# Filler matmuls between the stages of the attention edge loop on TensorE

A Trainium2 kernel in raw Bass, reviewed for correctness before it was run.

## The reference

~~~python
import numpy as np
import jax
import jax.numpy as jnp
def _softmax(x, axis=-1):
    return jax.nn.softmax(x, axis=axis)
def _gelu(x):
    return jax.nn.gelu(x, approximate=True)
def _silu(x):
    return jax.nn.silu(x)
def _sigmoid(x):
    return jax.nn.sigmoid(x)
def _layernorm(x, axis=-1, eps=1e-05):
    m = jnp.mean(x, axis=axis, keepdims=True)
    v = jnp.var(x, axis=axis, keepdims=True)
    return (x - m) / jnp.sqrt(v + eps)
def _scatter_add(tgt, idx, src, axis=0):
    return tgt.at[idx].add(src)
def _segment_sum(src, seg, n):
    return jax.ops.segment_sum(src, seg, n)
kernel_name = 'mk_gnn_preln_d4_gnn_r32_1f10a5'
def setup_inputs(seed: int=0):
    np.random.seed(seed)
    _w = jnp.asarray
    def _rec_inputs():
        import jax
        import jax.numpy as jnp
        _gk = jax.random.key(seed)
        x = -0.0005121 + 1.001 * jax.random.normal(jax.random.fold_in(_gk, 1), (3125, 32), jnp.float32)
        _s = jax.random.randint(jax.random.fold_in(_gk, 2), (25000,), 0, 3125, jnp.int32)
        _d = jax.random.randint(jax.random.fold_in(_gk, 3), (25000,), 0, 3125, jnp.int32)
        _loop = jnp.arange(3125, dtype=jnp.int32)
        src = jnp.concatenate([_s, _d, _loop])
        dst = jnp.concatenate([_d, _s, _loop])
        _o = jnp.argsort(dst, stable=True)
        src = src[_o]
        dst = dst[_o]
        edge_attr_16 = 0.000196303 + 1.00016 * jax.random.normal(jax.random.fold_in(_gk, 12), (53125, 16), jnp.float32)
        edge_type_20 = jax.random.randint(jax.random.fold_in(_gk, 14), (53125,), 0, 20, jnp.int32)
        return (x, src, dst, edge_attr_16, edge_type_20)
    x, src, dst, edge_attr_16, edge_type_20 = _rec_inputs()
    def _L0_gnn_setup():
        import jax, jax.numpy as jnp
        import numpy as np
        N = 3125
        E = 50000
        R = 20
        B = 8
        F_IN = 32
        H = 32
        F_OUT = 32
        def _rel_layer(x, src, dst, etypes, V, a, w_loop, bias, activation=None):
            W = jnp.einsum('rb,bio->rio', a, V)
            seg = dst.astype(jnp.int32) * R + etypes.astype(jnp.int32)
            agg = jax.ops.segment_sum(x[src], seg, num_segments=N * R)
            agg = agg.reshape(N, R, -1)
            h = jnp.einsum('nri,rio->no', agg, W) + x @ w_loop + bias
            if activation is not None:
                h = activation(h)
            return h
        key = jax.random.key(seed)
        ks = jax.random.split(key, 10)
        s = 1.0 / np.sqrt(F_IN)
        return {'x': jax.random.normal(ks[0], (N, F_IN), dtype=jnp.float32), 'src': jax.random.randint(ks[1], (E,), 0, N, dtype=jnp.int32), 'dst': jax.random.randint(ks[2], (E,), 0, N, dtype=jnp.int32), 'etypes': jax.random.randint(ks[3], (E,), 0, R, dtype=jnp.int32), 'V1': jax.random.normal(ks[4], (B, F_IN, H), dtype=jnp.float32) * s, 'a1': jax.random.normal(ks[5], (R, B), dtype=jnp.float32) * s, 'loop1': jax.random.normal(ks[6], (F_IN, H), dtype=jnp.float32) * s, 'b1': jnp.zeros((H,), dtype=jnp.float32), 'V2': jax.random.normal(ks[7], (B, H, F_OUT), dtype=jnp.float32) * s, 'a2': jax.random.normal(ks[8], (R, B), dtype=jnp.float32) * s, 'loop2': jax.random.normal(ks[9], (H, F_OUT), dtype=jnp.float32) * s, 'b2': jnp.zeros((F_OUT,), dtype=jnp.float32)}
    _L0_gnn_all = _L0_gnn_setup()
    _L0_gnn_in = {k: v for k, v in _L0_gnn_all.items() if k in ('V1', 'a1', 'loop1', 'b1', 'V2', 'a2', 'loop2', 'b2')}
    del _L0_gnn_all
    def _L1_gnn_setup():
        import jax, jax.numpy as jnp
        import numpy as np
        N_NODES = 50000
        N_EDGES = 50000
        D_FEAT = 32
        key = jax.random.key(seed)
        kx, ke = jax.random.split(key)
        x = jax.random.normal(kx, (N_NODES, D_FEAT), dtype=jnp.float32)
        edge_index = jax.random.randint(ke, (2, N_EDGES), 0, N_NODES, dtype=jnp.int64)
        return {'x': x, 'edge_index': edge_index, 'num_nodes': N_NODES}
    _L1_gnn_all = _L1_gnn_setup()
    _L1_gnn_in = {k: v for k, v in _L1_gnn_all.items() if k in ()}
    del _L1_gnn_all
    def _L2_gnn_setup():
        import jax, jax.numpy as jnp
        import numpy as np
        N_NODES = 50000
        N_EDGES = 50000
        D_NODE = 32
        D_EDGE = 16
        H = 64
        F_OUT = 32
        N_OUT = 32
        def _mlp_params(key, d_in, d_h, d_out):
            k1, k2 = jax.random.split(key)
            s1 = 1.0 / np.sqrt(d_in)
            s2 = 1.0 / np.sqrt(d_h)
            return (jax.random.uniform(k1, (d_in, d_h), jnp.float32, -s1, s1), jnp.zeros((d_h,), jnp.float32), jax.random.uniform(k2, (d_h, d_out), jnp.float32, -s2, s2), jnp.zeros((d_out,), jnp.float32))
        def _mlp(h, W1, b1, W2, b2):
            return jax.nn.relu(jax.nn.relu(h @ W1 + b1) @ W2 + b2)
        key = jax.random.key(seed)
        kx, ke, ka, kf, kb, kn = jax.random.split(key, 6)
        x = jax.random.normal(kx, (N_NODES, D_NODE), jnp.float32)
        edge_index = jax.random.randint(ke, (2, N_EDGES), 0, N_NODES, jnp.int64)
        edge_attr = jax.random.normal(ka, (N_EDGES, D_EDGE), jnp.float32)
        d_flow_in = 2 * D_NODE + D_EDGE
        W1f, b1f, W2f, b2f = _mlp_params(kf, d_flow_in, H, F_OUT)
        W1b, b1b, W2b, b2b = _mlp_params(kb, d_flow_in, H, F_OUT)
        W1n, b1n, W2n, b2n = _mlp_params(kn, 2 * F_OUT, H, N_OUT)
        return dict(x=x, edge_index=edge_index, edge_attr=edge_attr, W1f=W1f, b1f=b1f, W2f=W2f, b2f=b2f, W1b=W1b, b1b=b1b, W2b=W2b, b2b=b2b, W1n=W1n, b1n=b1n, W2n=W2n, b2n=b2n)
    _L2_gnn_all = _L2_gnn_setup()
    _L2_gnn_in = {k: v for k, v in _L2_gnn_all.items() if k in ('W1f', 'b1f', 'W2f', 'b2f', 'W1b', 'b1b', 'W2b', 'b2b', 'W1n', 'b1n', 'W2n', 'b2n')}
    del _L2_gnn_all
    def _L3_gnn_setup():
        import jax, jax.numpy as jnp
        import numpy as np
        N_NODES = 3125
        N_EDGES = 100000
        D_IN = 32
        N_HEADS = 4
        D_HEAD = 8
        key = jax.random.key(seed)
        k1, k2, k3, k4, k5, k6, k7 = jax.random.split(key, 7)
        scale = 1.0 / np.sqrt(D_IN)
        x = jax.random.normal(k1, (N_NODES, D_IN), dtype=jnp.float32)
        Wq = jax.random.normal(k2, (D_IN, N_HEADS * D_HEAD), dtype=jnp.float32) * scale
        Wk = jax.random.normal(k3, (D_IN, N_HEADS * D_HEAD), dtype=jnp.float32) * scale
        Wv = jax.random.normal(k4, (D_IN, N_HEADS * D_HEAD), dtype=jnp.float32) * scale
        Wo = jax.random.normal(k5, (N_HEADS * D_HEAD, D_IN), dtype=jnp.float32) * scale
        src = jax.random.randint(k6, (N_EDGES,), 0, N_NODES)
        dst = jax.random.randint(k7, (N_EDGES,), 0, N_NODES)
        edge_index = jnp.stack([src, dst], axis=0).astype(jnp.int64)
        return {'x': x, 'Wq': Wq, 'Wk': Wk, 'Wv': Wv, 'Wo': Wo, 'edge_index': edge_index}
    _L3_gnn_all = _L3_gnn_setup()
    _L3_gnn_in = {k: v for k, v in _L3_gnn_all.items() if k in ('Wq', 'Wk', 'Wv', 'Wo')}
    del _L3_gnn_all
    return {'x': x, 'src': src, 'dst': dst, 'edge_attr_16': edge_attr_16, 'edge_type_20': edge_type_20, 'L0_gnn_V1': _L0_gnn_in['V1'], 'L0_gnn_a1': _L0_gnn_in['a1'], 'L0_gnn_loop1': _L0_gnn_in['loop1'], 'L0_gnn_b1': _L0_gnn_in['b1'], 'L0_gnn_V2': _L0_gnn_in['V2'], 'L0_gnn_a2': _L0_gnn_in['a2'], 'L0_gnn_loop2': _L0_gnn_in['loop2'], 'L0_gnn_b2': _L0_gnn_in['b2'], 'L2_gnn_W1f': _L2_gnn_in['W1f'], 'L2_gnn_b1f': _L2_gnn_in['b1f'], 'L2_gnn_W2f': _L2_gnn_in['W2f'], 'L2_gnn_b2f': _L2_gnn_in['b2f'], 'L2_gnn_W1b': _L2_gnn_in['W1b'], 'L2_gnn_b1b': _L2_gnn_in['b1b'], 'L2_gnn_W2b': _L2_gnn_in['W2b'], 'L2_gnn_b2b': _L2_gnn_in['b2b'], 'L2_gnn_W1n': _L2_gnn_in['W1n'], 'L2_gnn_b1n': _L2_gnn_in['b1n'], 'L2_gnn_W2n': _L2_gnn_in['W2n'], 'L2_gnn_b2n': _L2_gnn_in['b2n'], 'L3_gnn_Wq': _L3_gnn_in['Wq'], 'L3_gnn_Wk': _L3_gnn_in['Wk'], 'L3_gnn_Wv': _L3_gnn_in['Wv'], 'L3_gnn_Wo': _L3_gnn_in['Wo']}
def reference(x, src, dst, edge_attr_16, edge_type_20, L0_gnn_V1, L0_gnn_a1, L0_gnn_loop1, L0_gnn_b1, L0_gnn_V2, L0_gnn_a2, L0_gnn_loop2, L0_gnn_b2, L2_gnn_W1f, L2_gnn_b1f, L2_gnn_W2f, L2_gnn_b2f, L2_gnn_W1b, L2_gnn_b1b, L2_gnn_W2b, L2_gnn_b2b, L2_gnn_W1n, L2_gnn_b1n, L2_gnn_W2n, L2_gnn_b2n, L3_gnn_Wq, L3_gnn_Wk, L3_gnn_Wv, L3_gnn_Wo):
    import jax
    import jax.numpy as jnp
    def _L0_gnn_ref(x, src, dst, etypes, V1, a1, loop1, b1, V2, a2, loop2, b2):
        import jax, jax.numpy as jnp
        import numpy as np
        N = 3125
        E = 50000
        R = 20
        B = 8
        F_IN = 32
        H = 32
        F_OUT = 32
        def _rel_layer(x, src, dst, etypes, V, a, w_loop, bias, activation=None):
            W = jnp.einsum('rb,bio->rio', a, V)
            seg = dst.astype(jnp.int32) * R + etypes.astype(jnp.int32)
            agg = jax.ops.segment_sum(x[src], seg, num_segments=N * R)
            agg = agg.reshape(N, R, -1)
            h = jnp.einsum('nri,rio->no', agg, W) + x @ w_loop + bias
            if activation is not None:
                h = activation(h)
            return h
        h = _rel_layer(x, src, dst, etypes, V1, a1, loop1, b1, activation=jax.nn.relu)
        h = _rel_layer(h, src, dst, etypes, V2, a2, loop2, b2, activation=None)
        return h
    def _L1_gnn_ref(x, edge_index, num_nodes):
        import jax, jax.numpy as jnp
        import numpy as np
        N_NODES = 50000
        N_EDGES = 50000
        D_FEAT = 32
        src = edge_index[0]
        dst = edge_index[1]
        msgs = x[src]
        out = jax.ops.segment_sum(msgs, dst, num_segments=num_nodes)
        return out
    def _L2_gnn_ref(x, edge_index, edge_attr, W1f, b1f, W2f, b2f, W1b, b1b, W2b, b2b, W1n, b1n, W2n, b2n):
        import jax, jax.numpy as jnp
        import numpy as np
        N_NODES = 50000
        N_EDGES = 50000
        D_NODE = 32
        D_EDGE = 16
        H = 64
        F_OUT = 32
        N_OUT = 32
        def _mlp_params(key, d_in, d_h, d_out):
            k1, k2 = jax.random.split(key)
            s1 = 1.0 / np.sqrt(d_in)
            s2 = 1.0 / np.sqrt(d_h)
            return (jax.random.uniform(k1, (d_in, d_h), jnp.float32, -s1, s1), jnp.zeros((d_h,), jnp.float32), jax.random.uniform(k2, (d_h, d_out), jnp.float32, -s2, s2), jnp.zeros((d_out,), jnp.float32))
        def _mlp(h, W1, b1, W2, b2):
            return jax.nn.relu(jax.nn.relu(h @ W1 + b1) @ W2 + b2)
        past, future = (edge_index[0], edge_index[1])
        x_past = x[past]
        x_future = x[future]
        fwd_in = jnp.concatenate([x_future, x_past, edge_attr], axis=1)
        flow_fwd = _mlp(fwd_in, W1f, b1f, W2f, b2f)
        fwd_agg = jax.ops.segment_sum(flow_fwd, future, num_segments=x.shape[0])
        bwd_in = jnp.concatenate([x_past, x_future, edge_attr], axis=1)
        flow_bwd = _mlp(bwd_in, W1b, b1b, W2b, b2b)
        bwd_agg = jax.ops.segment_sum(flow_bwd, past, num_segments=x.shape[0])
        flow_total = jnp.concatenate([fwd_agg, bwd_agg], axis=1)
        return _mlp(flow_total, W1n, b1n, W2n, b2n)
    def _L3_gnn_ref(x, Wq, Wk, Wv, Wo, edge_index):
        import jax, jax.numpy as jnp
        import numpy as np
        N_NODES = 3125
        N_EDGES = 100000
        D_IN = 32
        N_HEADS = 4
        D_HEAD = 8
        N = x.shape[0]
        src, dst = (edge_index[0], edge_index[1])
        q = (x @ Wq).reshape(N, N_HEADS, D_HEAD)
        k = (x @ Wk).reshape(N, N_HEADS, D_HEAD)
        v = (x @ Wv).reshape(N, N_HEADS, D_HEAD)
        inv_sqrt_d = jnp.asarray(1.0 / np.sqrt(D_HEAD), dtype=x.dtype)
        scores = jnp.einsum('ehd,ehd->eh', q[dst], k[src]) * inv_sqrt_d
        m = jax.ops.segment_max(scores, dst, num_segments=N)
        m = jnp.where(jnp.isfinite(m), m, jnp.zeros_like(m))
        e = jnp.exp(scores - m[dst])
        denom = jax.ops.segment_sum(e, dst, num_segments=N)
        msg = jax.ops.segment_sum(e[:, :, None] * v[src], dst, num_segments=N)
        attn_out = msg / jnp.maximum(denom, 1e-16)[:, :, None]
        out = attn_out.reshape(N, N_HEADS * D_HEAD) @ Wo
        return x + out
    edge_index = jnp.stack([src, dst])
    h = jnp.maximum(_layernorm(x, axis=-1), 0.0)
    x = x + _L0_gnn_ref(h, src, dst, edge_type_20, L0_gnn_V1, L0_gnn_a1, L0_gnn_loop1, L0_gnn_b1, L0_gnn_V2, L0_gnn_a2, L0_gnn_loop2, L0_gnn_b2)
    h = jnp.maximum(_layernorm(x, axis=-1), 0.0)
    x = x + _L1_gnn_ref(h, edge_index, 3125)
    h = jnp.maximum(_layernorm(x, axis=-1), 0.0)
    x = x + _L2_gnn_ref(h, edge_index, edge_attr_16, L2_gnn_W1f, L2_gnn_b1f, L2_gnn_W2f, L2_gnn_b2f, L2_gnn_W1b, L2_gnn_b1b, L2_gnn_W2b, L2_gnn_b2b, L2_gnn_W1n, L2_gnn_b1n, L2_gnn_W2n, L2_gnn_b2n)
    h = jnp.maximum(_layernorm(x, axis=-1), 0.0)
    x = x + _L3_gnn_ref(h, L3_gnn_Wq, L3_gnn_Wk, L3_gnn_Wv, L3_gnn_Wo, edge_index)
    return x
_drawn_inputs = setup_inputs
def setup_inputs(seed=0):
    import zlib
    import numpy as np
    out = dict(_drawn_inputs(seed))
    spreads = {'L0_gnn_b1': (0.0, 0.383),
     'L0_gnn_b2': (0.0, 0.636),
     'L2_gnn_b1f': (0.0, 0.8),
     'L2_gnn_b2f': (0.0, 2.0),
     'L2_gnn_b1b': (0.0, 0.8),
     'L2_gnn_b2b': (0.0, 0.744),
     'L2_gnn_b1n': (0.0, 2.0),
     'L2_gnn_b2n': (0.0, 2.0)}
    factors = {'edge_attr_16': 8.0,
     'L2_gnn_W1f': 4.17,
     'L2_gnn_W2f': 4.681,
     'L2_gnn_W1b': 5.384,
     'L2_gnn_W2b': 3.431,
     'L3_gnn_Wq': 59.58,
     'L3_gnn_Wk': 59.673}
    for name, (base, spread) in spreads.items():
        noise = np.random.default_rng([zlib.crc32(name.encode()), seed]).standard_normal(out[name].shape)
        drawn = base * np.exp(spread * noise) if base else spread * noise
        out[name] = jnp.asarray(drawn.astype(out[name].dtype))
    for name, factor in factors.items():
        out[name] = (out[name] * factor).astype(out[name].dtype)
    return out
~~~

## The kernel before

This version passed the check below.

Parts that the change does not touch are left out, as marked.

~~~python
from contextlib import ExitStack
import concourse.bass as bass
from concourse import mybir
ALU = mybir.AluOpType
ACT = mybir.ActivationFunctionType
F32 = mybir.dt.float32
BF16 = mybir.dt.bfloat16
F16 = mybir.dt.float16
I32 = mybir.dt.int32
U32 = mybir.dt.uint32
AX_X = mybir.AxisListType.X
P = 128
N = 3125
E = 53125
R = 20
NBASIS = 8
F = 32
FE = 16
HID = 64
HEADS, DH = 4, 8
LN_EPS = 1e-5
NB = (N + P - 1) // P
NP_ = NB * P
LAST = N - (NB - 1) * P
EP, EC = 125, 425
assert EP * EC == E
G = 8
BUFS = 5
T = ((E - NB) // P + NB + BUFS * G - 1) // (BUFS * G) * (BUFS * G)
ROUNDS = T // G // BUFS
ONE, DSTL, SRC, TYPE, REC = FE, FE + 1, FE + 2, FE + 3, FE + 4
SG = 5
SB = 5
assert EC % (SG * SB) == 0
QJ = (NB // 4) * P + LAST
NEG = -1.0e30
OW = F + HEADS
BANK = 512
# ... lines 39 to 67 left out
def build(nc, a, out):
    ctx = ExitStack()
    def sb(stack, name, shape, dt=F32):
        return stack.enter_context(nc.sbuf_tensor(name, shape, dt))
    def ps(stack, name, shape, dt=F32):
        return stack.enter_context(nc.psum_tensor(name, shape, dt))
    taken = []
    def sem(stack, name):
        taken.append(stack.enter_context(nc.semaphore(name)))
# ... lines 77 to 88 left out
    with ctx:
        d = {
            "sorted": nc.dram_tensor("sorted_edges", (T * P, REC), F32, kind="Internal").ap(),
            "messages": nc.dram_tensor("message_table", (NP_ * R, F), F32, kind="Internal").ap(),
            "nodes": nc.dram_tensor("node_table", (NP_, F), F32, kind="Internal").ap(),
            "src_rows": nc.dram_tensor("source_rows", (T, P), F16, kind="Internal").ap(),
            "kv": nc.dram_tensor("kv_table", (NP_, 2 * F), F32, kind="Internal").ap(),
        }
        s = {
            "ident": sb(ctx, "ident", [P, P]),
            "identb": sb(ctx, "identb", [P, P], BF16),
            "iota": sb(ctx, "iota", [P, P]),
            "iotab": sb(ctx, "iota_bf16", [P, P], BF16),
# ... lines 102 to 114 left out
        s["moved"] = {name: [ctx.enter_context(nc.semaphore(f"{name}_moved{b}")) for b in range(BUFS)]
# ... lines 116 to 133 left out
def sort_edges(nc, a, s, d, sb, ps, sem):
    with ExitStack() as st:
# ... lines 136 to 142 left out
        with ExitStack() as st2:
# ... lines 144 to 170 left out
            with nc.Block() as block:
# ... lines 172 to 185 left out
                def _(pool):
                    pool.memset(s["ident"][:], 0.0).then_inc(consts, 1)
                    pool.memset(s["identb"][:], 0.0).then_inc(consts, 1)
                    pool.memset(s["ones"][:], 1.0).then_inc(consts, 1)
                    pool.memset(below[:], 0.0).then_inc(consts, 1)
                    pool.iota(s["iota"][:], pattern=[[1, P]], base=0, channel_multiplier=0,
                              allow_small_or_imprecise_dtypes=True).then_inc(consts, 1)
                    pool.iota(s["iotab"][:], pattern=[[1, P]], base=0, channel_multiplier=0,
                              allow_small_or_imprecise_dtypes=True).then_inc(consts, 1)
                    pool.iota(tno, pattern=[[1, T]], base=0, channel_multiplier=0,
                              allow_small_or_imprecise_dtypes=True).then_inc(consts, 1)
                    pool.wait_ge(consts, 7)
                    for m in (s["ident"], s["identb"]):
                        pool.affine_select(out=m[:], in_=m[:], compare_op=ALU.not_equal, fill=1.0, base=0,
                                           pattern=[[-1, P]], channel_multiplier=1).then_inc(consts, 1)
# ... lines 201 to 265 left out
                def _(pe):
                    pe.wait_ge(consts, 10)
                    pe.wait_ge(counts_ready, 1)
                    pe.matmul(pcnt[:, 0:NB], s["ones"][0:EP, :], cnt[:], start=True, stop=True)
                    pe.matmul(pcnt[:, NB:2 * NB], below[0:EP, :], cnt[:], start=False, stop=True,
                              skip_group_check=True).then_inc(counts_ready, 1)
                    pe.wait_ge(cols, 1)
                    pe.matmul(pcol[0:NB, 0:1], upto[0:1, :], s["ones"][0:1, 0:1], start=True, stop=True)\
                        .then_inc(cols, 1)
                    pe.wait_ge(tmap, 1)
                    pe.matmul(pdb[0:1, 0:T], s["ones"][0:NB, 0:1], past, start=True, stop=True)\
                        .then_inc(tmap, 1)
        with ExitStack() as st2:
# ... lines 279 to 285 left out
            with nc.Block() as block:
# ... lines 287 to 300 left out
                AHEAD = 3
# ... lines 302 to 384 left out
TURNS = (NB + 3) // 4
def relation_weights(a, sb, sem, st, layer):
    V = sb(st, f"basis{layer}", [F, NBASIS, F])
    coef = sb(st, f"coef{layer}", [F, R * NBASIS])
    W = sb(st, f"w_rel{layer}", [F, R, F])
# ... lines 390 to 408 left out
def table_stage(nc, a, s, d, sb, ps, sem, st, layer, W, w_ready):
# ... lines 410 to 453 left out
    def pe_part(pe):
# ... lines 455 to 458 left out
        for b in range(NB):
# ... lines 460 to 462 left out
            for j in range(2):
                last = pe.matmul(py[b % 2][j][:, 0:half], s["hT"][0:F, b * P:(b + 1) * P],
                                 w2[:, j * half:(j + 1) * half], start=True, stop=True)
            last.then_inc(made, 1)
    return {"sp": sp_part, "dve": dve_part, "act": act_part, "pe": pe_part}
def add_up_pass(nc, s, sb, ps, sem, name, table, index, init, finish):
    with ExitStack() as st:
# ... lines 470 to 476 left out
        with nc.Block() as block:
# ... lines 478 to 502 left out
            def _(pe):
# ... lines 504 to 506 left out
                with pe.Fori(0, ROUNDS) as i:
                    for b in range(BUFS):
# ... lines 509 to 512 left out
                        for t in range(G):
                            col = pe.snap(regs[t], min_val=0, max_val=(NB - 1) * F)
                            last = pe.matmul(acc[:, bass.ds(col, F)], hot[b][:, t, :], rows[b][:, t, :],
                                             start=False, stop=True, skip_group_check=True)
                        last.then_inc(used, 1)
            if "sp" in parts:
                block.sync(parts["sp"])
        finish(st, acc)
def clear_acc(pe, s, zeros, banks):
    for bank in banks:
        pe.matmul(bank, s["ones"][0:1, :], zeros[0:1, :], start=True, stop=True, skip_group_check=True)
def relational_layers(nc, a, s, d, sb, ps, sem):
    def layer(k, after, load=None, **more):
        with ExitStack() as st0:
            loop = sb(st0, f"w_loop{k}", [F + 1, F])
            loop_in = sem(st0, f"loop_in{k}")
            def init(st, acc):
# ... lines 530 to 535 left out
                def pe_part(pe):
                    pe.wait_ge(loop_in, 32)
                    for b in range(NB):
                        pe.matmul(acc[:, b * F:(b + 1) * F], s["hT"][:, b * P:(b + 1) * P], loop[:],
                                  start=(b * F % BANK == 0), stop=True, skip_group_check=True)
                return {"sp": sp_part, "pe": pe_part, **more}
            add_up_pass(nc, s, sb, ps, sem, f"rel{k}", d["messages"], s["idx_msg"], init, after)
# ... lines 543 to 580 left out
def sum_layer(nc, a, s, d, sb, ps, sem, more):
# ... lines 582 to 584 left out
    GT = G - PT
    MIDDLE = NP_ // 2
    chunks = (T + P - 1) // P
    with ExitStack() as st:
# ... lines 589 to 595 left out
        with ExitStack() as st2:
            pt = ps(st2, "p_sum_source", [P, BANK])
            with nc.Block() as block:
                @block.gpsimd
                def _(pool):
                    pool.iota(node[:], pattern=[[P, NB]], base=-MIDDLE, channel_multiplier=1,
                              allow_small_or_imprecise_dtypes=True).then_inc(numbered, 1)
                @block.vector
                def _(dve):
# ... lines 605 to 629 left out
        with ExitStack() as st2:
# ... lines 631 to 644 left out
            with nc.Block() as block:
# ... lines 646 to 696 left out
                def _(pe):
# ... lines 698 to 702 left out
                    with pe.Fori(0, rounds) as i:
                        for b in range(bufs):
# ... lines 705 to 715 left out
                            for t in range(GT):
                                col = pe.snap(regs[t], min_val=0, max_val=(NB - 1) * F)
                                pe.matmul(acc[:, bass.ds(col, F)], hot[b][:, t, :], rows[b][:, t, :],
                                          start=False, stop=True, skip_group_check=True)
                            pe.wait_ge(pick_taken, g + 1)
                            for t in range(PT):
                                col = pe.snap(regs[GT + t], min_val=0, max_val=(NB - 1) * F)
                                for k in range(3):
                                    last = pe.matmul(acc[:, bass.ds(col, F)], hotb[b][:, t, :],
                                                     picked[b % 2][:, (3 * t + k) * F:(3 * t + k + 1) * F],
                                                     start=False, stop=True, skip_group_check=True)
                            last.then_inc(used, 1)
            residual_norm(nc, s, d, sb, ps, sem, "b", acc)
def to_row(ap):
    return ap.rearrange("(z f) -> z f", z=1)
XW = 2 * F + FE + 1
def flow_front(nc, a, s, sb, sem, st):
# ... lines 733 to 786 left out
    def pool_part(pool):
        pool.iota(f["iotaj"][:], pattern=[[1, QJ]], base=0, channel_multiplier=0,
                  allow_small_or_imprecise_dtypes=True).then_inc(const, 1)
    return f, {"sp": sp_part, "dve": dve_part, "pool": pool_part}
def flow_layer(nc, a, s, d, sb, ps, sem, front):
    G = 4
    rounds = T // G // BUFS
    stage = stages(rounds)
    with ExitStack() as st:
# ... lines 796 to 800 left out
        with ExitStack() as st2:
            ibuf = [sb(st2, f"flow_index{b}", [P, G], U32) for b in range(BUFS)]
            hot = [sb(st2, f"flow_onehot{b}", [P, G, P], BF16) for b in range(BUFS)]
            X = [sb(st2, f"flow_x{b}", [P, G, XW]) for b in range(BUFS)]
            OT = sb(st2, "flow_onehot_turned", [P, G, P], BF16)
            hpart = sb(st2, "flow_h_parts", [P, 3, NB * F])
            XT = sb(st2, "flow_x_turned", [XW, G * P])
            H = sb(st2, "flow_hidden", [2 * HID, G * P])
            M = [sb(st2, f"flow_messages{b}", [P, 3, G, 2 * F]) for b in range(BUFS)]
            S = [sb(st2, f"flow_by_q{b}", [P, G, 3, 4 * F], BF16) for b in range(BUFS)]
            J = [sb(st2, f"flow_onehot_j{b}", [P, G, QJ], BF16) for b in range(BUFS)]
            pOT = ps(st2, "p_onehot_turned", [P, 2 * BANK], BF16)
            pXT = ps(st2, "p_x_turned", [P, BANK])
            pH = ps(st2, "p_hidden", [P, BANK])
            pQ = ps(st2, "p_dst_rows", [P, BANK])
            (h_parts, vs, indexed, hot_ready, used, go, ot_done, ot_copied, q_done, q_copied, ea_copied, xt_done,
             xt_copied, h_done, hid_ready, m_done, ms, msg_ready, m_taken) = (
# ... lines 818 to 822 left out
            with nc.Block() as block:
# ... lines 824 to 835 left out
                def _(dve):
# ... lines 837 to 839 left out
                    MS = 3
# ... lines 841 to 876 left out
                def _(act):
# ... lines 878 to 886 left out
                    def destinations(i, g, b):
                        act.wait_ge(q_done, g + 1)
                        act.copy(X[b][:, :, F:2 * F], pQ[:, 0:G * F].rearrange("p (t f) -> p t f", f=F))\
                            .then_inc(q_copied, 1)
                    def inputs(i, g, b):
# ... lines 892 to 901 left out
                def _(pe):
# ... lines 903 to 905 left out
                    def turn_onehots(i, g, b):
                        pe.wait_ge(hot_ready, g + 1)
                        for t in range(G):
                            last = pe.transpose(pOT[:, t * P:(t + 1) * P], hot[b][:, t, :], s["identb"][:])
                        last.then_inc(ot_done, 1)
                    def pick_destinations(i, g, b, products):
# ... lines 912 to 914 left out
                        for n in products:
                            t, k = divmod(n, 3)
                            last = pe.matmul(pQ[:, t * F:(t + 1) * F], OT[:, t, :],
                                             top(hpart[:])[:, k, bass.ds(col(b, t), F)], start=(k == 0), stop=(k == 2))
                        if products[-1] == 3 * G - 1:
# ... lines 920 to 927 left out
                    def first_products(i, g, b):
                        pe.wait_ge(xt_copied, g + 1)
                        pe.wait_ge(m_taken, g + 1)
                        pe.matmul(pH[:], W1[:], XT[:], start=True, stop=True).then_inc(h_done, 1)
                    def second_products(i, g, b):
                        pe.wait_ge(hid_ready, g + 1)
                        for t in range(G):
                            last = pe.matmul(pH[:, 2 * t * F:2 * (t + 1) * F], H[:, t * P:(t + 1) * P], W2[:],
                                             start=True, stop=True)
                        last.then_inc(m_done, 1)
                    def add_up(i, g, b, products):
                        if products[0] == 0:
                            pe.wait_ge(msg_ready, g + 1)
                        for n in products:
                            t, k = divmod(n, 3)
                            pe.matmul(accF[:, bass.ds(col(b, t), F)], hot[b][:, t, :], top(M[b][:])[:, k, t, 0:F],
                                      start=False, stop=True, skip_group_check=True)
                            for lo, hi in ((0, BANK), (BANK, QJ)):
                                last = pe.matmul(accB[:, lo:hi], S[b][:, t, k, :],
                                                 J[b][:, t, lo:hi], start=False, stop=True, skip_group_check=True)
                        if products[-1] == 3 * G - 1:
                            last.then_inc(used, 1)
# ... lines 950 to 966 left out
        with ExitStack() as st2:
            FT = [sb(st2, f"flow_total_turned{i}", [2 * F, 4 * P]) for i in range(2)]
            HT = sb(st2, "node_hidden", [HID + 1, TURNS * 4 * P])
# ... lines 970 to 975 left out
            with nc.Block() as block:
# ... lines 977 to 1009 left out
                def _(pe):
# ... lines 1011 to 1025 left out
                    for c in range(TURNS):
# ... lines 1027 to 1032 left out
                        pe.matmul(po[0:HID, (c % 2) * BANK:(c % 2) * BANK + n], Wn1[:], FT[c % 2][:, 0:n],
                                  start=True, stop=True).then_inc(h_done, 1)
                    pe.wait_ge(h_ready, TURNS)
                    pe.wait_ge(x_ready, 1)
                    for b in range(NB):
                        last = pe.matmul(po[:, b * F:(b + 1) * F], HT[:, b * P:(b + 1) * P], Wn2[:],
                                         start=True, stop=True)
                    last.then_inc(o_done, 1)
def attention_layer(nc, a, s, d, out, sb, ps, sem):
    with ExitStack() as st:
# ... lines 1043 to 1045 left out
        O = sb(st, "tile_sums", [P, T, OW])
# ... lines 1047 to 1049 left out
        with ExitStack() as st2:
# ... lines 1051 to 1058 left out
            with nc.Block() as block:
# ... lines 1060 to 1094 left out
                def _(pe):
# ... lines 1096 to 1098 left out
                    for c in range(TURNS):
# ... lines 1100 to 1102 left out
                        for b in range(4 * c, min(4 * c + 4, NB)):
                            last = pe.matmul(pp[c % 2][:, 3 * F * (b % 4):3 * F * (b % 4 + 1)],
                                             s["hT"][0:F, b * P:(b + 1) * P], Wp[:], start=True, stop=True)
                        last.then_inc(q_done, 1)
        with ExitStack() as st2:
            PR = 4
            ibuf = [sb(st2, f"att_index{b}", [P, G], U32) for b in range(BUFS)]
            hot = [sb(st2, f"att_onehot{b}", [P, G, P], BF16) for b in range(BUFS)]
            KV = [sb(st2, f"att_kv_rows{b}", [P, G, 2 * F]) for b in range(BUFS)]
            OT = [sb(st2, f"att_onehot_turned{b}", [P, G, P], BF16) for b in range(BUFS)]
# ... lines 1113 to 1119 left out
            pOT = ps(st2, "p_att_onehot", [P, 2 * BANK], BF16)
            pQ = ps(st2, "p_att_rows", [P, BANK])
            pP = ps(st2, "p_att_parts", [P, 2 * BANK], BF16)
            pR = [ps(st2, f"p_att_scores{t}", [P, BANK]) for t in range(PR)]
# ... lines 1124 to 1134 left out
            with nc.Block() as block:
# ... lines 1136 to 1147 left out
                def _(dve):
                    VS = 3
# ... lines 1150 to 1157 left out
                    def scores(i, g, b):
                        v = Steps(dve, vs, g * VS)
                        dve.wait_ge(gathered[b], i * (16 * G) + 16 * G)
                        dve.wait_ge(q_done, g + 1)
                        v.done(dve.tensor_tensor(prod[:], pQ[:, 0:G * F].rearrange("p (t f) -> p t f", f=F),
                                                 KV[b][:, :, 0:F], ALU.mult))
                        v.done(dve.tensor_reduce(sc[b][:, 0].rearrange("p t h -> p (t h)"),
                                                 prod[:].rearrange("p t (h e) -> p (t h) e", e=DH), AX_X, ALU.add))
                        split_parts(dve, v, sc[b][:]).then_inc(parts_ready, 1)
                        assert v.count == VS
                    def maxima(i, g, b, tiles):
                        if tiles[0] == 0:
                            dve.wait_ge(max_kept, g + 1)
                        for t in tiles:
                            dve.wait_ge(score_done, g * G + t + 1)
                            dve.tensor_reduce(tm[b][:, 0, t, :], pR[t % PR][:].rearrange("p (h e) -> p h e", h=HEADS),
                                              AX_X, ALU.max).then_inc(max_ready, 1)
                    def maxima_parts(i, g, b):
                        dve.wait_ge(max_ready, g * G + G + PR)
                        split_parts(dve, Steps(dve, ts, g), tm[b][:]).then_inc(tparts_ready, 1)
                    def gaps(i, g, b):
                        dve.wait_ge(rows_done, g + 1)
                        dve.tensor_tensor(gap[:], sc[b][:, 0], pO[:, 0:G * HEADS].rearrange("p (t h) -> p t h", h=HEADS),
                                          ALU.subtract).then_inc(gap_ready, 1)
                    def messages(i, g, b):
                        dve.wait_ge(e_ready, g + 1)
                        v = Steps(dve, mst, g * 2)
                        v.done(dve.tensor_tensor(msg[b][:, 0, :, 0:F].rearrange("p t (h e) -> p t h e", e=DH),
                                                 KV[b][:, :, F:2 * F].rearrange("p t (h e) -> p t h e", e=DH),
                                                 msg[b][:, 0, :, F:OW].unsqueeze(3).to_broadcast([P, G, HEADS, DH]),
                                                 ALU.mult))
                        split_parts(dve, v, msg[b][:]).then_inc(mparts_ready, 1)
                    def step(i, k):
                        stage(indices, i, k, 0)
                        stage(maxima, i, k, 2, range(0, G // 2))
                        stage(gaps, i, k, 3)
                        stage(onehots, i, k, 0)
                        stage(messages, i, k, 3)
                        stage(scores, i, k, 1)
                        stage(maxima, i, k, 2, range(G // 2, G))
                        stage(maxima_parts, i, k, 2)
                    pipeline(dve, ROUNDS, step, 3)
                @block.scalar
                def _(act):
                    def masks(i, g, b):
                        act.wait_ge(ot_done, g + 1)
                        flat = lambda x: x[:].rearrange("p t e -> p (t e)")
                        act.copy(flat(OT[b]), pOT[:]).then_inc(ot_copied, 1)
                        act.activation(flat(away[b]), pOT[:], ACT.Identity, scale=-NEG, bias=negb[:, 0:1])\
                            .then_inc(ot_copied, 1)
                    def parts(i, g, b):
                        act.wait_ge(parts_turned, g + 1)
                        act.copy(partT[b][:], pP[0:3 * G * HEADS, 0:P]).then_inc(parts_copied, 1)
                    def exponentials(i, g, b):
                        act.wait_ge(gap_ready, g + 1)
                        act.activation(msg[b][:, 0, :, F:OW], gap[:], ACT.Exp).then_inc(e_ready, 1)
                    def keep_maxima(i, g, b):
                        act.wait_ge(max_ready, g * G + G + PR)
                        act.copy(tmax[:, bass.ds(g * G, G), :], tm[b][:, 0]).then_inc(max_kept, 1)
                    def keep_sums(i, g, b):
                        act.wait_ge(o_done, g + 1 + BUFS)
                        act.copy(O[:, bass.ds(g * G, G), :].rearrange("p t w -> p (t w)"), pO[:, 0:G * OW])\
                            .then_inc(o_copied, 1)
                    act.sem_inc(max_kept, BUFS)
                    def step(i, k):
                        stage(exponentials, i, k, 3)
                        stage(masks, i, k, 0)
                        stage(parts, i, k, 1)
                        stage(keep_sums, i, k, 3)
                        stage(keep_maxima, i, k, 2)
                    pipeline(act, ROUNDS, step, 3)
                @block.tensor
                def _(pe):
                    regs = [pe.alloc_register(f"att_col{t}") for t in range(G)]
                    def turn_onehots(i, g, b):
                        pe.wait_ge(hot_ready, g + 1)
                        for t in range(G):
                            last = pe.transpose(pOT[:, t * P:(t + 1) * P], hot[b][:, t, :], s["identb"][:])
                        last.then_inc(ot_done, 1)
                    def load_columns(i, g, b):
                        pe.load(regs, s["dcol"][0:1, 0, bass.ds(g * G, G)])
                    def pick_q(i, g, b, tiles):
                        if tiles[0] == 0:
                            pe.wait_ge(ot_copied, g * 2 + 2)
                        for t in tiles:
                            c = pe.snap(regs[t], min_val=0, max_val=(NB - 1) * F)
                            for k in range(3):
                                last = pe.matmul(pQ[:, t * F:(t + 1) * F], OT[b][:, t, :], top(q[:])[:, k, bass.ds(c, F)],
                                                 start=(k == 0), stop=(k == 2))
                        if tiles[-1] == G - 1:
                            last.then_inc(q_done, 1)
                    def turn_parts(i, g, b):
                        pe.wait_ge(parts_ready, g + 1)
                        pe.sem_inc(go_pe, 1)
                        pe.transpose(pP[0:3 * G * HEADS, 0:P], top(sc[b][:].rearrange("p k t h -> p (k t h)")),
                                     s["identb"][:]).then_inc(parts_turned, 1)
                    def masked_scores(i, g, b, t):
                        if t == 0:
                            pe.wait_ge(parts_copied, g + 1)
                        pe.wait_ge(max_ready, g * G + t + 1)
                        r = pR[t % PR][:].rearrange("p (h e) -> p h e", h=HEADS)
                        pe.matmul(r, s["identb"][:], away[b][:, t, :].unsqueeze(1).to_broadcast([P, HEADS, P]),
                                  start=True, stop=False, skip_group_check=True)
                        for h in range(HEADS):
                            last = pe.matmul(r[:, h, :], pick[:, t * HEADS + h, :], partT[b][:],
                                             start=False, stop=True, skip_group_check=True)
                        last.then_inc(score_done, 1)
                    def pick_maxima(i, g, b):
                        pe.wait_ge(tparts_ready, g + 1)
                        pe.wait_ge(o_copied, g + 1)
                        for t in range(G):
                            for k in range(3):
                                last = pe.matmul(pO[:, t * HEADS:(t + 1) * HEADS], OT[b][:, t, :],
                                                 top(tm[b][:])[:, k, t, :], start=(k == 0), stop=(k == 2))
                        last.then_inc(rows_done, 1)
                    def add_up(i, g, b):
                        pe.wait_ge(mparts_ready, g + 1)
                        for t in range(G):
                            for k in range(3):
                                last = pe.matmul(pO[:, t * OW:(t + 1) * OW], hot[b][:, t, :], top(msg[b][:])[:, k, t, :],
                                                 start=(k == 0), stop=(k == 2))
                        last.then_inc(o_done, 1)
                    pe.sem_inc(o_done, BUFS)
                    pe.sem_inc(o_copied, 1)
                    pe.sem_inc(max_ready, PR)
                    def step(i, k):
                        for t in range(G // 2):
                            stage(masked_scores, i, k, 2, t)
                            if t == G // 2 - 1:
                                stage(pick_maxima, i, k, 3)
                            stage(pick_q, i, k, 1, (2 * t, 2 * t + 1))
                        for t in range(G // 2, G):
                            stage(masked_scores, i, k, 2, t)
                            if t == G // 2 + 1:
                                stage(turn_onehots, i, k, 0)
                        stage(add_up, i, k, 3)
                        stage(turn_parts, i, k, 1)
                        stage(load_columns, i, k, 0)
                    pipeline(pe, ROUNDS, step, 3)
        with ExitStack() as st2:
            begin = sb(st2, "block_begins", [P, T])
            end = sb(st2, "block_ends", [P, T])
            dblk = sb(st2, "tile_blocks", [1, T + 1])
            edge = sb(st2, "block_edges", [1, 2 * T])
            m1 = sb(st2, "max_so_far", [P, HEADS, T])
            m2 = sb(st2, "max_of_block", [P, HEADS, T])
            w = sb(st2, "tile_weight", [P, T, HEADS])
            den = sb(st2, "softmax_sum", [P, NB, HEADS])
            att = sb(st2, "attended", [P, NB, F])
            aT = sb(st2, "attended_turned", [F, NP_])
            keep = sb(st2, "block_goes_on", [P, T])
            anyt = sb(st2, "any_tile_rows", [P, NB])
            a3 = sb(st2, "block_sums", [P, NB, OW])
            pa = ps(st2, "p_any_tile", [P, BANK])
            pt = [ps(st2, f"p_att_t{i}", [P, BANK]) for i in range(2)]
            po = ps(st2, "p_att_out", [P, 2 * BANK])
            vs, e_ready, rep, gap, wexp, att_ready, turned, taken, o_done, x_ready, x_out = (
                sem(st2, f"join_{n}") for n in ("steps", "edges_ready", "replicated", "gap_ready", "exp_ready",
                                                "att_ready", "turned", "taken", "out_done",
                                                "x_ready", "x_out"))
            O4 = O[:, :, 0:F].rearrange("p t (h e) -> p t h e", e=DH)
            with nc.Block() as block:
                @block.vector
                def _(dve):
                    v = Steps(dve, vs)
                    v.done(dve.tensor_tensor(s["x"][:], s["x"][:], s["h"][:], ALU.add))
                    v.done(dve.tensor_copy(dblk[:, 0:T], s["dcol"][:, 1, :]))
                    v.done(dve.memset(edge[:], NEG))
                    v.done(dve.tensor_tensor(edge[:, 1:T], dblk[:, 1:T], dblk[:, 0:T - 1], ALU.not_equal))
                    v.done(dve.tensor_scalar(edge[:, 1:T], edge[:, 1:T], NEG, None, ALU.mult))
                    dve.tensor_copy(edge[:, T:2 * T - 1], edge[:, 1:T]).then_inc(e_ready, 1)
                    dve.wait_ge(rep, 1)
                    v.done(dve.tensor_copy(begin[:], po[:, 0:T]))
                    v.done(dve.tensor_copy(end[:], po[:, BANK:BANK + T]))
                    v.done(dve.tensor_scalar(keep[:], begin[:], 0.0, None, ALU.is_equal))
                    v.done(dve.tensor_copy(anyt[:], pa[:, 0:NB]))
                    for h in range(HEADS):
                        last = dve.tensor_tensor_scan(m1[:, h, :], begin[:], tmax[:, :, h], 2 * NEG, ALU.add, ALU.max)
                    v.done(last)
                    for h in range(HEADS):
                        last = dve.tensor_tensor_scan(m2[:, h, ::-1], end[:, ::-1], m1[:, h, ::-1], 2 * NEG,
                                                      ALU.add, ALU.max)
                    v.done(last)
                    dve.tensor_tensor(w[:], tmax[:], m2[:].rearrange("p h t -> p t h"), ALU.subtract).then_inc(gap, 1)
                    dve.wait_ge(wexp, 1)
                    for lo in range(0, T, T // 2):
                        sl = slice(lo, lo + T // 2)
                        dve.tensor_tensor(O4[:, sl], O4[:, sl], w[:, sl].unsqueeze(3)
                                          .to_broadcast([P, T // 2, HEADS, DH]), ALU.mult)
                        v.done(dve.tensor_tensor(O[:, sl, F:OW], O[:, sl, F:OW], w[:, sl], ALU.mult))
                    for c in range(OW):
                        last = dve.tensor_tensor_scan(O[:, :, c], keep[:], O[:, :, c], 0.0, ALU.mult, ALU.add)
                    v.done(last)
                    regs = [dve.alloc_register(f"last_tile{r}") for r in range(NB)]
                    dve.load(regs, s["last_tile"][:])
                    flat = O[:].rearrange("p t w -> p (t w)")
                    for b in range(NB):
                        at = dve.snap(regs[b], min_val=0, max_val=(T - 1) * OW)
                        last = dve.tensor_scalar(a3[:, b, :], flat[:, bass.ds(at, OW)], anyt[:, b:b + 1], None, ALU.mult)
                    v.done(last)
                    v.done(dve.tensor_scalar(den[:], a3[:, :, F:OW], 1.0e-16, None, ALU.max))
                    v.done(dve.reciprocal(den[:], den[:]))
                    dve.tensor_tensor(att[:].rearrange("p b (h e) -> p b h e", e=DH),
                                      a3[:, :, 0:F].rearrange("p b (h e) -> p b h e", e=DH),
                                      den[:].unsqueeze(3).to_broadcast([P, NB, HEADS, DH]), ALU.mult)\
                        .then_inc(att_ready, 1)
                    for c in range(TURNS):
                        n = min(4, NB - 4 * c) * P
                        dve.wait_ge(turned, c + 1)
                        dve.tensor_copy(aT[:, 4 * P * c:4 * P * c + n], pt[c % 2][0:F, 0:n]).then_inc(taken, 1)
                    dve.wait_ge(o_done, 1)
                    dve.tensor_tensor(s["x"][:], po[:, 0:NB * F], s["x"][:], ALU.add).then_inc(x_ready, 1)
                @block.scalar
                def _(act):
                    act.wait_ge(gap, 1)
                    act.activation(w[:], w[:], ACT.Exp).then_inc(wexp, 1)
                @block.tensor
                def _(pe):
                    pe.wait_ge(e_ready, 1)
                    pe.matmul(pa[:, 0:NB], s["ones"][0:1, :], s["any_tile"][:], start=True, stop=True)
                    pe.matmul(po[:, 0:T], s["ones"][0:1, :], edge[:, 0:T], start=True, stop=True)
                    pe.matmul(po[:, BANK:BANK + T], s["ones"][0:1, :], edge[:, T:2 * T], start=True, stop=True)\
                        .then_inc(rep, 1)
                    pe.wait_ge(att_ready, 1)
                    for c in range(TURNS):
                        if c >= 2:
                            pe.wait_ge(taken, c - 1)
                        for b in range(4 * c, min(4 * c + 4, NB)):
                            last = pe.transpose(pt[c % 2][0:F, (b % 4) * P:(b % 4 + 1) * P], att[:, b, :],
                                                s["ident"][:])
                        last.then_inc(turned, 1)
                    pe.wait_ge(taken, TURNS)
                    for b in range(NB):
                        last = pe.matmul(po[:, b * F:(b + 1) * F], aT[:, b * P:(b + 1) * P], Wo[:],
                                         start=True, stop=True)
                    last.then_inc(o_done, 1)
                @block.sync
                def _(sp):
                    sp.wait_ge(x_ready, 1)
                    sp.dma_start(out[0:(NB - 1) * P, :].rearrange("(b p) f -> p b f", p=P),
                                 s["x"][:, 0:(NB - 1) * F].rearrange("p (b f) -> p b f", f=F)).then_inc(x_out, 16)
                    sp.dma_start(out[(NB - 1) * P:N, :], s["x"][0:LAST, (NB - 1) * F:NB * F]).then_inc(x_out, 16)
                    sp.wait_ge(x_out, 32)
_INS = ["x", "src", "dst", "edge_attr_16", "edge_type_20",
        "L0_gnn_V1", "L0_gnn_a1", "L0_gnn_loop1", "L0_gnn_b1", "L0_gnn_V2", "L0_gnn_a2", "L0_gnn_loop2", "L0_gnn_b2",
        "L2_gnn_W1f", "L2_gnn_b1f", "L2_gnn_W2f", "L2_gnn_b2f", "L2_gnn_W1b", "L2_gnn_b1b", "L2_gnn_W2b", "L2_gnn_b2b",
        "L2_gnn_W1n", "L2_gnn_b1n", "L2_gnn_W2n", "L2_gnn_b2n",
        "L3_gnn_Wq", "L3_gnn_Wk", "L3_gnn_Wv", "L3_gnn_Wo"]
def kernel(**inputs):
    import numpy as np
    import concourse.bacc as bacc
    from concourse.bass_utils import run_bass_kernel_spmd
    nc = bacc.Bacc("TRN2", target_bir_lowering=False, num_devices=1)
    arrays, aps = {}, {}
    for name in _INS:
        array = np.ascontiguousarray(inputs[name])
        arrays[f"in_{name}"] = array
        aps[name] = nc.dram_tensor(f"in_{name}", array.shape, mybir.dt.from_np(array.dtype), kind="ExternalInput").ap()
    out = nc.dram_tensor("out_x", (N, F), F32, kind="ExternalOutput").ap()
# ... lines 1417 to 1419 left out
~~~

## The change

The attention edge loop leaves TensorE waiting between its score, pick and transpose stages, and an idle array falls back to its slow clock. The change issues a small bf16 matmul before and after every masked-score tile, so that the array stays active. The filler multiplies the identity by a slice of `q` that is already resident, and writes to the upper half of the `pQ` bank, whose columns no stage uses. It needs no semaphore, and the results stay as they were.

~~~diff
--- before.py
+++ after.py
@@ -1276,19 +1276,26 @@
                             for k in range(3):
                                 last = pe.matmul(pO[:, t * OW:(t + 1) * OW], hot[b][:, t, :], top(msg[b][:])[:, k, t, :],
                                                  start=(k == 0), stop=(k == 2))
                         last.then_inc(o_done, 1)
+                    def stay_busy():
+                        pe.matmul(pQ[:, BANK // 2:BANK], s["identb"][:], q[:, 0, 0:BANK // 4].bitcast(BF16),
+                                  start=True, stop=True, skip_group_check=True)
                     pe.sem_inc(o_done, BUFS)
                     pe.sem_inc(o_copied, 1)
                     pe.sem_inc(max_ready, PR)
                     def step(i, k):
                         for t in range(G // 2):
+                            stay_busy()
                             stage(masked_scores, i, k, 2, t)
+                            stay_busy()
                             if t == G // 2 - 1:
                                 stage(pick_maxima, i, k, 3)
                             stage(pick_q, i, k, 1, (2 * t, 2 * t + 1))
                         for t in range(G // 2, G):
+                            stay_busy()
                             stage(masked_scores, i, k, 2, t)
+                            stay_busy()
                             if t == G // 2 + 1:
                                 stage(turn_onehots, i, k, 0)
                         stage(add_up, i, k, 3)
                         stage(turn_parts, i, k, 1)
~~~

## The check

The check is the build for the chip, then a run in the instruction-level simulator with its race detector on. The run must end, and the outputs must be finite and agree with the reference within bounds. The ways it can end:

A. it passes
B. a data race: two accesses to the same memory (SBUF, PSUM or DRAM) that nothing orders, a PSUM bank conflict among them
C. a semaphore race: a wait that different increments can meet, or an increment or clear that is not ordered with a wait and can change what the wait sees
D. deadlock or hang: instructions wait on each other for ever, whether the build finds the cycle, the simulator stops, or the run times out
E. NaN or inf turns up in an output or on the way
F. wrong values: finite, but they differ from the reference by more than the check allows
G. a read of memory that was never written or still holds another tile's data, or an access out of bounds
H. the build refuses the kernel: no space, an operand or instruction that the hardware rules do not allow, or a check of the builder such as low-precision accumulation
I. the chip stops the program with an error

## The review, before the run

**Filler operand values (least trust).** The moving operand is `q[:, 0, 0:BANK // 4].bitcast(BF16)`. That is 128 fp32 words per partition seen as 256 bf16 elements.

- The other use of `q` in the loop goes through `top(q[:])`, which is taken to select the upper bf16 half of each word. The filler also takes the lower halves.
- Part 0 of these three-part splits stays full fp32. `gaps` uses `sc[b][:, 0]` as the exact score, and `VS == 3` leaves `split_parts` only two instructions, which fill parts 1 and 2. The producer of `q` is not shown, but it has the same layout.
- A lower half is therefore sixteen mantissa bits of a projection result, close to uniform. Read as bf16, its exponent field is all ones with probability 1/256.
- The slice has 128 × 128 = 16384 lower halves, so about 64 are NaN or inf patterns.
- A column of 128 rows holds at least one with probability 1 − (255/256)^128, about 0.39. About 50 of the 256 output columns become NaN in all partitions, because the identity's zeros times NaN or inf give NaN.
- Nothing reads columns 256–511 of `pQ`, so `out` is untouched. A simulator that demands finite values of each instruction objects at the first filler, in the first step of the pipeline.

**PSUM bank of the filler.** `pQ` is `[P, BANK]` fp32, exactly one 2 KiB bank. `scores` on VectorE reads `pQ[:, 0:G * F]`, columns 0–255; the filler writes columns 256–511 of the same bank and partitions. The Trainium skill's PSUM page says a TensorE write and a VectorE read on one bank and quadrant collide even at disjoint columns.

- The last `pick_q`, tiles 6 and 7 at `t == 3`, raises `q_done`. VectorE may then start `scores`.
- PE goes on to `t = 4..7` with eight fillers.
- The only waits there are `max_ready` (`g * G + t + 1`, primed with `PR` = 4), which need maxima 0–3, and `hot_ready` in `turn_onehots`. VectorE issues maxima 0–3 and `onehots` before `scores`, so neither wait orders the read.
- The first wait covering the read is `pe.wait_ge(parts_ready, g + 1)` in `turn_parts`, at the end of the step.

The old code was safe because PE left `pQ` alone until that wait. This is a second fault. It needs stage 1, so it first appears one step later than the NaN.

**Accumulation flags.** `start=True` clears the written bits of the whole bank. No filler falls between `k=0` and `k=2` of a `pick_q` tile, and tiles begin with `start=(k == 0)`. Data in columns 0–255 stays, so no wrong sums follow.

**Semaphores.** The filler neither waits nor increments. The counts of `q_done`, `score_done`, `max_ready`, `o_done` and `parts_ready` are unchanged over the 55 groups (T = 440, ROUNDS = 11). No new wait cycle appears.

**Initialisation and lifetime.** `identb` comes from the sort phase and `q` from the preceding Block. The loop only reads both. No operand is unwritten.

**Shapes and build rules.** The stationary operand is 128 × 128 bf16 and the moving operand has 256 columns. The output is 256 fp32 columns starting at byte 1024 of one bank. Both operands are bf16, and `skip_group_check=True` silences the group check. No allocation is added; PSUM use stays as it was.

**Slot reuse.** Fillers at the head of the next step come after `turn_parts`, so `scores` of the previous group has finished. Filler against filler is in order on one engine.

The order of detection decides between E and B. The NaN arises in step 0, before VectorE first reads `pQ`.

A 0.07, B 0.36, C 0.01, D 0.01, E 0.48, F 0.02, G 0.03, H 0.02, I 0.00
Forecast: E

## The result

The version produced NaN or inf.

~~~text
NonfiniteError: att_q_parts has 60 nan elements, 0.18310546875%
~~~

## The repair

A later version passed the same check. Against the failing version:

~~~diff
--- before.py
+++ after.py
@@ -1272,26 +1272,27 @@
                         last.then_inc(rows_done, 1)
                     def add_up(i, g, b):
                         pe.wait_ge(mparts_ready, g + 1)
                         for t in range(G):
                             for k in range(3):
                                 last = pe.matmul(pO[:, t * OW:(t + 1) * OW], hot[b][:, t, :], top(msg[b][:])[:, k, t, :],
                                                  start=(k == 0), stop=(k == 2))
                         last.then_inc(o_done, 1)
                     def stay_busy():
-                        pe.matmul(pQ[:, BANK // 2:BANK], s["identb"][:], q[:, 0, 0:BANK // 4].bitcast(BF16),
+                        pe.matmul(pP[:].bitcast(F32)[:, 0:BANK // 2], s["identb"][0:3 * G * HEADS, :], pick[:, 0:2, :],
                                   start=True, stop=True, skip_group_check=True)
                     pe.sem_inc(o_done, BUFS)
                     pe.sem_inc(o_copied, 1)
                     pe.sem_inc(max_ready, PR)
                     def step(i, k):
                         for t in range(G // 2):
-                            stay_busy()
+                            if t:
+                                stay_busy()
                             stage(masked_scores, i, k, 2, t)
                             stay_busy()
                             if t == G // 2 - 1:
                                 stage(pick_maxima, i, k, 3)
                             stage(pick_q, i, k, 1, (2 * t, 2 * t + 1))
                         for t in range(G // 2, G):
                             stay_busy()
                             stage(masked_scores, i, k, 2, t)
                             stay_busy()
~~~

## Which parts matter

Each of these was run through the same check:

- only the part of the repair at lines 1281 to 1281 (from `pe.matmul(pQ[:, BANK // 2:BANK], s["identb"][:], q[:, 0, 0:BANK // 4].`) of the failing version: failed with a data race ("PsumBankConflict: PSUM bank conflict (core 0): Activation READ(p_att_parts) and the earlier PE WRITE(p_att_parts) both use PSUM bank 2, partitions 0-31, and nothing orders them: the earlier instruction is PE instruction #11672 and engine Activation is only synchronized with PE instructions through #11671. Two engines may not access one 2048-byte PSUM bank within the same 32-partition quadrant at the same time, reads included and whether or not their bytes overlap (here partitions 0-127 on PE and 0-95 on Activation): the bank is one single-ported RAM per ")
- only the part of the repair at lines 1288 to 1288 (from `stay_busy()`) of the failing version: produced NaN or inf, as before

## Why

**The fault.** The filler takes `q[:, 0, 0:BANK // 4].bitcast(BF16)` as its moving operand. That slice is 128 fp32 words per partition, read as 256 bf16 elements. Every second element is the lower half of an fp32 word, sixteen mantissa bits, which is not a number in its own right.

The tool's figures identify the operand. 60 divided by 0.18310546875% is 32768, which is 128 partitions times 256 elements. That is the filler's view of `q`, not the whole tensor.

Half of that view, 16384 elements, are lower halves. If their bits are close to uniform, the eight exponent bits are all ones once in 256. That gives about 64 patterns, nearly all of them NaN. The message counts 60.

The other printed use of `q` is in `pick_q`, through `top(q[:])`. The version before the change passed that way. The body of `top` is left out; its use fits a view of the upper halves only. The fp32 values in `q` need not be wrong for this message to come about.

The filler has no stage and no wait, and the slice is the same each time. The first filler that runs therefore already reads these patterns. Its output goes to columns 256–511 of `pQ`, which no printed line reads, so the message is about the operand and not about `out`.

**The repair, line 1281.** The new operands are `s["identb"][0:3 * G * HEADS, :]` and `pick[:, 0:2, :]`. Neither is a bitcast of split fp32 data. With this line alone no NaN is reported and the run fails instead with a data race. The line cures the non-finite read and does not merely hide it: the meaningless bits are no longer an operand.

The same line moves the output to the bank of `pP`, and this creates the new race:

- `turn_parts`, near the end of a step, writes `pP[0:3 * G * HEADS, 0:P]` and raises `parts_turned`.
- `parts` on ScalarE then copies that area out and raises `parts_copied`.
- PE next meets a wait for that copy in `masked_scores` at `t == 0`: `pe.wait_ge(parts_copied, g + 1)`.
- The first filler at `t == 0` stands before that wait.

The race message gives partitions 0–127 on PE and 0–95 on Activation. The transpose writes only 96 partitions, so the 128-partition PE write is a filler. Its 256 fp32 columns cover bf16 columns 0–511, so it would also overwrite the columns `0:P` still to be copied.

**The repair, line 1288.** `if t:` drops that one filler. In a step that follows a `turn_parts`, the remaining ones come after the `parts_copied` wait and before the next `turn_parts`. Alone, this line leaves the NaN as before, so it has nothing to do with the reported failure. It is needed because of the new output bank, and the two together pass.

**What the evidence does not settle.** Moving the output out of `pQ` also removes a second hazard. After the last `pick_q` raises `q_done`, `scores` on VectorE may read `pQ[:, 0:G * F]` while the fillers for `t = 4..7` write the same bank. The waits in between depend on maxima and one-hots that VectorE issues before `scores`. The checker's rule, "reads included and whether or not their bytes overlap", would apply. A finite operand with the output left in `pQ` was not run. The lines that fill `q` and `pick` are left out.

## On a chip

By the printed code the NaN itself would do no harm on a chip: it would land in columns 256–511 of `pQ`, which nothing reads, and later tiles start with `start=(k == 0)` in other columns. The filler's place in the `pQ` bank is another matter: the Trainium skill's PSUM page says a TensorE write and a VectorE read on one bank and quadrant at the same time raise an error and can return wrong data even at disjoint columns, and the code leaves the two unordered (not run).

## The review in hindsight

The forecast was right, and so was the cause. The deciding step was to ask what the bitcast makes of the lower halves: "The slice has 128 × 128 = 16384 lower halves, so about 64 are NaN or inf patterns." The run reported 60.

Since the producer of `q` is not printed, the review inferred that part 0 stays full fp32 from `gaps` reading `sc[b][:, 0]` and from `VS == 3`. Lower halves of zero would have given no NaN, and the tool's count bears the inference out.

The review also put the two suspected faults in order: the NaN needs only the first filler, while the `pQ` conflict needs a group in stage 1. That separated E from B. The run ended with the NaN and reported no `pQ` conflict; the partial repair shows that the checker enforces that rule, on another bank.

## What to carry to other kernels

When a filler instruction borrows a resident buffer as an operand, check that every element of the view is a finite number. A bf16 bitcast of fp32 data exposes the lower halves of the words as elements; where their bits are close to uniform, about one in 256 of them reads as NaN or inf, and for an operand of a plain matmul the simulator objects even if the result is never used. Then check the bank the filler writes, not just the columns: a PSUM bank that another engine reads or writes within the same 32-partition quadrant needs an order against each filler, so check that every filler stands after the wait that closes one such access and before the instruction that releases the next.
